# A change to a kernel

A Trainium2 kernel in raw Bass. Each change is traced through the code before it is run; then its result is given, and at the end why.

## The inputs

From the reference program:

~~~python
kernel_name = 'mk_gnn_preln_d4_gnn_r32_772ee2'
~~~

The reference program's inputs, by name, type and shape:

~~~text
x: float32 [3125, 96]
src: int32 [53125]
dst: int32 [53125]
edge_attr_4: float32 [53125, 4]
L0_gnn_W_in: float32 [96, 96]
L0_gnn_b_in: float32 [96]
L0_gnn_gcn_W: float32 [3, 96, 96]
L0_gnn_gcn_b: float32 [3, 96]
L0_gnn_W_out: float32 [96, 96]
L0_gnn_b_out: float32 [96]
L1_gnn_W_node: float32 [96, 96]
L1_gnn_b_node: float32 [96]
L1_gnn_g_node: float32 [96]
L1_gnn_beta_node: float32 [96]
L1_gnn_W_edge: float32 [4, 96]
L1_gnn_b_edge: float32 [96]
L1_gnn_g_edge: float32 [96]
L1_gnn_beta_edge: float32 [96]
L1_gnn_W_msg: float32 [288, 96]
L1_gnn_b_msg: float32 [96]
L1_gnn_g_msg: float32 [96]
L1_gnn_beta_msg: float32 [96]
L2_gnn_W: float32 [96, 96]
L2_gnn_att_src: float32 [96]
L2_gnn_att_dst: float32 [96]
L2_gnn_bias: float32 [96]
L3_gnn_Wl: float32 [96, 96]
L3_gnn_bl: float32 [96]
L3_gnn_Wr: float32 [96, 96]
L3_gnn_gamma: float32 [96]
L3_gnn_beta: float32 [96]
~~~

## The kernel

This version passes the check below. Parts that the changes do not touch are left out, as marked.

~~~python
import concourse.bass as bass
import numpy as np
from concourse import mybir
from contextlib import ExitStack
DT = mybir.dt
ALU = mybir.AluOpType
ACT = mybir.ActivationFunctionType
AX = mybir.AxisListType
N, E, D, DE = 3125, 53125, 96, 4
P = 125
B = N // P
T = E // P
W = 20
NWIN = -(-N // W)
NPAD = N + 1
U = 12
S = -(-(T + NWIN - 1) // U) * U
# ... lines 18 to 21 left out
RC, RR = 5, T // 5
ROUND = 12582912.0
G = 5
NG = B // G
STAT_GROUPS = [(i * 2000, 4, 500) for i in range(26)] + [(52000, 3, 375)]
# ... lines 27 to 29 left out
NCH = T // G
BY_PE = 5
GROUPS = (NCH - BY_PE) // 4
SHARES = ((0, 7), (7, 13), (13, 19), (19, B))
HOT_SLOTS = 14
LENT = 19
LENT_AT = {1: (0, 1, 2), 4: (3,), 6: (4,), 8: (5,)}
ZW = 340
ZERO_GROUPS = T * D // ZW // 5
EDGE_PRODUCTS = 2 * NG + 3 * (len(PB) + 1)
# ... lines 40 to 44 left out
SLOTS = 6
ESLOTS = 3
NEG_SLOPE, SOFTMAX_EPS = 0.2, 1e-16
# ... lines 48 to 53 stand in the diff
    fp32, fp16, bf16, i32, i16, u32 = DT.float32, DT.float16, DT.bfloat16, DT.int32, DT.int16, DT.uint32
    ctx = ExitStack()
    with ctx:
        def sb(name, shape, dt):
            return ctx.enter_context(nc.sbuf_tensor(name, shape, dt))
        def sem(name):
            return ctx.enter_context(nc.semaphore(name))
        def carver(region):
            at = [0]
            def take(lanes, words):
                piece = region[0:lanes, at[0]:at[0] + words]
                at[0] += words
                assert at[0] <= region.shape[1], at[0]
                return piece
# ... lines 68 to 81 stand in the diff
        SETUP = 12600
        X = sb("X", [P, B, D], fp32)
        AR = sb("arena", [128, 9125], fp32)
        ident = sb("ident", [P, P], fp32)
# ... lines 86 to 92 stand in the diff
        lnm = sb("lnm", [P, B], fp32)
        lnv = sb("lnv", [P, B], fp32)
        row_of = sb("row_of", [P, 2, B], i32)
        bn_rows = sb("bn_rows", [P, 2, D], fp32)
# ... lines 97 to 103 stand in the diff
        rows_i = take(1, 2 * T).bitcast(i32).rearrange("p (r t) -> p r t", r=2)
        cols = take(RR, 3 * RC).rearrange("p (r c) -> p r c", r=3)
        e_dst = take(RR, RC * P).bitcast(i32)
        e_src = take(RR, RC * P).bitcast(i32)
        f_q, f_r = take(RR, RC * P), take(RR, RC * P)
        sel = take(RR, RC * S // 2).bitcast(fp16).rearrange("p (c s) -> p c s", c=RC)
        sel_a = take(RR, S // 2).bitcast(fp16)
        tq = take(RR, 4 * RC * P // 2 ).bitcast(fp16).rearrange("p (q c i) -> p q c i", q=4, c=RC)
        wrow = take(P, S)
        trow = take(P, S)
        take = carver(AR)
# ... lines 115 to 117 left out
        slot_table = take(1, S // U * REGS).bitcast(i32).rearrange("p (g r) -> p g r", r=REGS)
        steps_upto = take(1, 2 * P).bitcast(i32)
# ... lines 120 to 122 left out
        run_ring = take(P, 2 * T).bitcast(i32).rearrange("p (r t) -> p r t", r=2)
        node_edge, counted = take(P, 2 * B), take(P, 2 * B)
        run_last = take(P, 1).bitcast(i32)
# ... lines 126 to 132 left out
        onehotR = [words[:, r * (B * W // 2):(r + 1) * (B * W // 2)].bitcast(fp16)
                   for words, n in ((hotsR, 8), (below_words, HOTS - 8)) for r in range(n)]
        def hot(s):
            return s % HOTS
        iota_n = X[:, :, :].rearrange("p b c -> p (b c)").bitcast(i16)[:, 0:3126]
# ... lines 138 to 144 stand in the diff
        Z = take(P, 4 * G * D).rearrange("p (s k c) -> p s k c", s=4, k=G)
        dst_last = take(P, 1).bitcast(i32)
# ... lines 147 to 150 left out
        dst_sb = QB[:, :, :, :].rearrange("p s k c -> p (s k c)")[:, 0:T].bitcast(i32)
# ... lines 152 to 154 left out
        CT_lent = CT[:, LENT:B, 0:N]
        take = carver(CT_words[:, LENT * NPAD // 2:])
        ea = take(DE + 1, 4 * G * P).rearrange("p (s w) -> p s w", s=4)
# ... lines 158 to 166 stand in the diff
        take = carver(AR)
        HS = take(P, B * (D + 1)).rearrange("p (b c) -> p b c", b=B)
# ... lines 169 to 176 left out
        cmax, dst_lin, dst_abs = (take(P, B) for _ in range(3))
        deg = sb("deg", [P, B], fp32)
        valid = sb("valid", [P, B], fp32)
        a_src, a_dst = valid[:, :], dinv[:, :]
        dst_first = sb("dst_first", [P, 1], i32)
        H = AR[0:P, 0:2400].rearrange("p (b c) -> p b c", c=D)
        SPL = AR[0:P, 2400:4800].bitcast(fp16).rearrange("p (s b c) -> p s b c", s=2, c=D)
        SPB = AR[0:P, 2400:4800].bitcast(fp16).rearrange("p (b c) -> p b c", c=2 * D)
        take = carver(AR[:, 4800:6000])
# ... lines 186 to 192 left out
        Y = AR[0:P, 2400:4800].rearrange("p (b c) -> p b c", c=D)
# ... lines 194 to 225 left out
        d_zero = [sem(f"d_zero{k}") for k in range(5)]
        zeros_set = sem("zeros_set")
        nf_stored, nf_back = sem("nf_stored"), sem("nf_back")
        sums_here = [sem(f"sums_here{g}") for g in range(NG)]
# ... lines 230 to 232 left out
        ct_done, ct_stored, ct_back = sem("ct_done"), sem("ct_stored"), sem("ct_back")
        split_p, src_loaded, src_read = sem("split_p"), sem("src_loaded"), sem("src_read")
# ... lines 235 to 242 left out
        ld_idx = sem("ld_idx")
        ld_d = [sem(f"ld_d{k}") for k in range(2)]
        st_s = [sem(f"st_s{k}") for k in range(2)]
        rows_here = [sem(f"rows_here{k}") for k in range(4)]
        pq_ready, p_stored, q_stored, q_first, d_scattered = (
            sem("pq_ready"), sem("p_stored"), sem("q_stored"), sem("q_first"), sem("d_scattered"))
        pre_psum, pre_relu, src_in, z_ready, q_step, s_step, y_done, sq_done, sq_summed, rpart_psum = (
            sem("pre_psum"), sem("pre_relu"), sem("src_in"), sem("z_ready"), sem("q_step"), sem("s_step"), sem("y_done"),
            sem("sq_done"), sem("sq_summed"), sem("rpart_psum"))
        last_idx, tails_hot, lanes_iota = sem("last_idx"), sem("tails_hot"), sem("lanes_iota")
        ld_dst, ld_last, node_part_done, layer_done = sem("ld_dst"), sem("ld_last"), sem("node_part_done"), sem("layer_done")
# ... lines 254 to 256 left out
        def chunks(eng, body):
            for c in range(5):
                body(0, c)
            with eng.Fori(0, (NCH - 9) // 4) as it:
                for c in range(5, 9):
                    body(it, c)
            for c in range(5, 9):
                body((NCH - 9) // 4, c)
        def ring(it, c, n):
            return c % n, it * (4 // n) + c // n
        def gathers_upto(it, c):
            slot, used = ring(it, c, 4)
            if isinstance(it, int) and it == 0 and c < BY_PE:
                return 16 * G * (used + 1)
            return used * (16 * (G - 1)) + 16 * (G - 1) + (32 if slot == 0 else 16)
        def share_at(it, c):
            if isinstance(it, int):
                return (0, c - 1) if it == 0 and 1 <= c < BY_PE else None
            return it + 1, c - BY_PE
        def hot_slot(q, b):
            return b - SHARES[q][0] + q % 2 * (HOT_SLOTS // 2)
        def before(it, c, end=NCH):
            return not isinstance(it, int) or 4 * it + c < end
        ld_edges, ld_rows, ld_w, ld_x, ld_p = sem("ld_edges"), sem("ld_rows"), sem("ld_w"), sem("ld_x"), sem("ld_p")
# ... lines 281 to 283 left out
        dve_chain = sem("dve_chain")
# ... lines 285 to 301 left out
        out_ready, stored = sem("out_ready"), sem("stored")
        block = ctx.enter_context(nc.Block())
        @block.sync
        def _(sp):
# ... lines 306 to 309 left out
            with nc.allow_non_contiguous_dma(reason="the last dst of each run"):
                sp.dma_start(run_last, dst_runs[:, T - 1:T]).then_inc(ld_edges, 16)
            for k in range(8):
# ... lines 313 to 321 stand in the diff
                sp.dma_start(tile, dram).then_inc(ld_e, 16)
            sp.wait_ge(zeros_set, 1)
            sp.wait_ge(attr_ones, 1)
            for i, (e0, tiles, n) in enumerate(STAT_GROUPS):
# ... lines 326 to 328 left out
                    sp.dma_start(attr[32 * t:32 * t + DE, i % 2, 0:n], edge_attr_T[:, e0 + t * n:e0 + t * n + n]).then_inc(ld_attr[i % 2], 16)
                if i in LENT_AT:
# ... lines 331 to 345 stand in the diff
            sp.dma_start(WT[D:128, 2, :], weights_T[10, 0:128 - D]).then_inc(ld_w, 16)
# ... lines 347 to 360 stand in the diff
                sp.dma_start(ea[0:DE, slot, :], edge_attr_T[:, bass.ds(i * (G * P), G * P)]).then_inc(ld_ea[slot], 16)
            def load_dst(it, c):
                slot, i = c % 2, it * 4 + c
                if isinstance(i, int) and i == 0:
                    sp.wait_ge(y_free, 1)
                    sp.wait_ge(d_scattered, 16 * B)
# ... lines 367 to 380 stand in the diff
                if before(it, c + 1):
                    load_dst(it, c + 1)
                if c == BY_PE + 2 and not isinstance(it, int):
                    load_src(it + 2)
                if c == BY_PE - 1:
                    load_src(1)
                if c >= 2:
                    store(it, c - 2)
# ... lines 389 to 397 stand in the diff
            store((NCH - 9) // 4, 8)
# ... lines 399 to 421 stand in the diff
            pool.iota(iota_n, pattern=[[1, 3126]], base=0, channel_multiplier=0).then_inc(pool_consts, 1)
            pool.iota(node_id[:, :], pattern=[[P, B]], base=0, channel_multiplier=1,
# ... lines 424 to 436 left out
            pool.memset(zeros[:, :], 0.0).then_inc(zeros_set, 1)
            pool.wait_ge(win_tables, 2)
            for q in range(2):
                for b in range(B):
# ... lines 441 to 443 left out
                    pool.indirect_dma_start(out=run_ring[:, n % 2, :], out_offset=None, in_=dst_runs,
                                            in_offset=bass.IndirectOffsetOnAxis(ap=row_of[:, q, b:b + 1].bitcast(u32), axis=0)
# ... lines 446 to 452 left out
            for g in range(NG):
                bl = slice(G * g, G * g + G)
                pool.wait_ge(means_known, g + 1)
                pool.tensor_tensor(H[:, bl, :], X[:, bl, :], lnm[:, bl].unsqueeze(2).to_broadcast([P, G, D]), ALU.add).then_inc(means_off, 1)
            pool.wait_ge(last_idx, 1)
            for k in range(5):
                pool.wait_ge(d_zero[k], 16 * ZERO_GROUPS)
            for b in range(B):
                if b % G == 0:
                    pool.wait_ge(prod_used, EDGE_PRODUCTS + b // G + 1)
# ... lines 463 to 475 stand in the diff
                reach(pool, sq_done, i - 3)
                for k in range(G if i < BY_PE else G - 1):
                    pool.indirect_dma_start(out=Z[:, slot, k, :], out_offset=None, in_=P_dram,
                                            in_offset=bass.IndirectOffsetOnAxis(ap=src_idx[:, i * G + k:i * G + k + 1].bitcast(u32), axis=0)
                                            ).then_inc(rows_here[slot], 16)
            pool.wait_ge(sq_summed, NCH)
            pool.iota(iota_f, pattern=[[1, P]], base=0, channel_multiplier=0,
                      allow_small_or_imprecise_dtypes=True).then_inc(lanes_iota, 1)
            for k in range(2):
                pool.wait_ge(st_s[k], 16 * (NCH // 2 + (k == 0)))
            pool.wait_ge(last_idx, 1)
            for b in range(B):
                pool.indirect_dma_start(out=H[:, b, :], out_offset=None, in_=S_dram,
                                        in_offset=bass.IndirectOffsetOnAxis(ap=row_of[:, 1, b:b + 1].bitcast(u32), axis=0)
                                        ).then_inc(sums_here[b // G], 16)
            pool.wait_ge(msg_scale, 1)
            for g in range(NG):
                bl = slice(G * g, G * g + G)
                pool.tensor_tensor(Y[:, bl, :], deg[:, bl].unsqueeze(2).to_broadcast([P, G, D]), bn_rows[:, 0:1, :].to_broadcast([P, G, D]),
                                   ALU.mult).then_inc(shifted, 1)
                pool.wait_ge(shifted, 2 * g + 1)
                pool.tensor_tensor(X[:, bl, :], X[:, bl, :], Y[:, bl, :], ALU.add).then_inc(shifted, 1)
# ... lines 498 to 505 left out
            for g in range(BY_DVE, NG):
                h = H[:, G * g:G * g + G, :]
                pool.tensor_tensor(h, h, bn_rows[:, 1:2, :].to_broadcast([P, G, D]), ALU.mult).then_inc(scaled_by_pool, 1)
                pool.wait_ge(scaled_by_pool, 2 * (g - BY_DVE) + 1)
                pool.tensor_tensor(h, h, bn_rows[:, 0:1, :].to_broadcast([P, G, D]), ALU.add).then_inc(scaled_by_pool, 1)
        @block.vector
        def _(dve):
            chain = [0]
            def link(ins):
                chain[0] += 1
                ins.then_inc(dve_chain, 1)
                dve.wait_ge(dve_chain, chain[0])
# ... lines 518 to 523 left out
            floor_div(r_w1[:, T - 1:T], rows_i[:, 1, T - 1:T], W)
            link(dve.tensor_tensor(r_d[:, 0:T - 1], r_w0[:, 1:T], r_w0[:, 0:T - 1], ALU.subtract))
            link(dve.tensor_tensor(r_d[:, T - 1:T], r_w1[:, T - 1:T], r_w0[:, T - 1:T], ALU.subtract))
# ... lines 527 to 530 left out
            link(dve.tensor_tensor(r_o, r_o, iota_s[0:1, 0:T], ALU.add))
            link(dve.memset(r_next, 30000.0))
            link(dve.tensor_copy(r_next[:, 0:T - 1], r_o[:, 1:T]))
# ... lines 534 to 562 left out
            for h in range(2):
                s = slice(h * HALF, (h + 1) * HALF)
# ... lines 565 to 591 left out
            for g in range(NG):
                bl = slice(G * g, G * g + G)
                dve.tensor_tensor(X[:, bl, :], X[:, bl, :], lnv[:, bl].unsqueeze(2).to_broadcast([P, G, D]), ALU.mult).then_inc(x_normed, 1)
            dve.wait_ge(runs_counted, 2 * B)
            link(dve.tensor_scalar(counted, counted, 0.5, 0.5 * T, ALU.mult, ALU.add))
            link(dve.scalar_tensor_tensor(upto_pos[:, :, :], upto_pos[:, :, :], float(T),
# ... lines 598 to 602 left out
            for own in CT_own:
                link(dve.tensor_tensor(own, own, identb[:, :].unsqueeze(1).to_broadcast([P, own.shape[1], P]), ALU.add))
            dve.engine_nop().then_inc(ct_done, 1)
            n_prod, n_chain, n_ready = [0], [0], [0]
            def over_blocks(v, nb=B):
                return v.unsqueeze(2).to_broadcast([P, nb, D])
            def over_nodes(v, nb=B):
                return v.to_broadcast([P, nb, D])
# ... lines 611 to 614 left out
            def products(use):
                for g in range(NG):
                    dve.wait_ge(prod_psum, n_prod[0] + 1)
                    use(slice(G * g, G * g + G), PO[n_prod[0] % 2][0:P, :, 0:D], g)
                    n_prod[0] += 1
                dve.wait_ge(prod_used, n_prod[0])
            def deviations(bl, nb):
                link(dve.tensor_reduce(lnm[:, bl], X[:, bl, :], AX.X, ALU.add))
                link(dve.tensor_scalar(lnm[:, bl], lnm[:, bl], -1.0 / D, None, ALU.mult))
                link(dve.tensor_tensor(H[:, bl, :], X[:, bl, :], over_blocks(lnm[:, bl], nb), ALU.add))
                link(dve.tensor_tensor(Y[:, bl, :], H[:, bl, :], H[:, bl, :], ALU.mult))
                link(dve.tensor_reduce(lnv[:, bl], Y[:, bl, :], AX.X, ALU.add))
            def layer_norm(known=False):
                if not known:
                    deviations(slice(0, B), B)
                dve.tensor_scalar(lnv[:, :], lnv[:, :], 1.0 / D, LN_EPS, ALU.mult, ALU.add).then_inc(var_ready, 1)
                rsqrt(lnv[:, :])
                for g in range(NG):
                    bl = slice(G * g, G * g + G)
                    ins = dve.scalar_tensor_tensor(H[:, bl, :], H[:, bl, :], 0.0, over_blocks(lnv[:, bl], G), ALU.max, ALU.mult)
                    ins.then_inc(h_ready, 1)
                    n_ready[0] += 1
            def blocks_of(k):
                n0, nn = PB[k]
                return slice(n0 // P, (n0 + nn) // P), nn // P
            def peaks(k):
                bl, nb = blocks_of(k)
                link(dve.tensor_reduce(row_top[:, bl], H[:, bl, :], AX.X, ALU.max))
            def scaled(k):
                bl, nb = blocks_of(k)
                link(dve.tensor_tensor(TMP[k], H[:, bl, :], over_blocks(dinv[:, bl], nb), ALU.mult))
            LATE = len(PB) - 2
            def find_scale():
# ... lines 648 to 656 left out
                link(dve.tensor_scalar(top.bitcast(i32), top.bitcast(i32), EXPONENT, None, ALU.bitwise_and))
# ... lines 658 to 660 left out
            def split(scale, scaled_first):
                reach(dve, agg_psum, len(PB) * n_split[0])
                n_split[0] += 1
                for k in range(len(PB)):
                    bl, nb = blocks_of(k)
                    v = TMP[k] if scaled_first else H[:, bl, :]
# ... lines 667 to 677 left out
            n_prod[0] += NG
# ... lines 679 to 683 left out
            dve.wait_ge(ld_p, 16 * 4)
            for l in range(3):
                find_scale()
# ... lines 687 to 693 stand in the diff
                    dve.wait_ge(prod_used, n_prod[0] + 1)
                    link(dve.tensor_tensor(TMP[k], TMP[k], over_nodes(ROWS[:, l:l + 1, :], nb), ALU.add))
                    ins = dve.scalar_tensor_tensor(H[:, bl, :], TMP[k], 0.0, H[:, bl, :], ALU.max, ALU.add)
# ... lines 697 to 710 left out
            link(dve.tensor_scalar(ecols[:, 3:5], ecols[:, 3:5], 1.0 / E, None, ALU.mult))
# ... lines 712 to 727 left out
            def deviations_summed(g):
                bl = slice(G * g, G * g + G)
                dve.wait_ge(off_squares, g + 1)
                link(dve.tensor_reduce(lnv[:, bl], Y[:, bl, :], AX.X, ALU.add))
            products(to_x)
            deviations_summed(NG - 1)
# ... lines 734 to 740 left out
            def sum_nodes(v, row):
                dve.tensor_reduce(row, v.rearrange("p b c -> p c b"), AX.X, ALU.add).then_inc(y_ready, 1)
                n_bn[0] += 1
                dve.wait_ge(bn_sum, n_bn[0])
            def batch_norm(v, square, gamma, beta, use):
# ... lines 746 to 754 left out
                for g in range(NG):
                    bl = slice(G * g, G * g + G)
# ... lines 757 to 766 left out
            link(dve.tensor_scalar(lnm[:, :], upto_pos[:, 0, :], 1.0, 0.0, ALU.subtract, ALU.max))
            dve.tensor_copy(row_of[:, 1, :], lnm[:, :]).then_inc(last_idx, 1)
# ... lines 769 to 777 stand in the diff
            link(dve.tensor_scalar(lnm[:, :], lnm[:, :], -float(T), None, ALU.mult))
            link(dve.tensor_tensor(lnm[:, :], lnm[:, :], upto_pos[:, 0, :], ALU.add))
# ... lines 780 to 782 left out
            products(copy_to(Y))
            dve.engine_nop().then_inc(pq_ready, 1)
            link(dve.tensor_reduce(top, Y.rearrange("p b c -> p (b c)"), AX.X, ALU.max, apply_absolute_value=True))
# ... lines 786 to 791 left out
            link(dve.tensor_scalar(top.bitcast(i32), top.bitcast(i32), EXPONENT, None, ALU.bitwise_and))
            link(dve.tensor_scalar(p_scales[:, 1:2], top, 2.0 ** -14, None, ALU.mult))
            link(dve.reciprocal(p_scales[:, 0:1], p_scales[:, 1:2]))
            link(dve.tensor_scalar(PH[:, 0, :, :], Y, p_scales[:, 0:1], None, ALU.mult))
# ... lines 796 to 802 stand in the diff
                    dve.wait_ge(src_loaded, g * 16 + 16)
                    reach(dve, src_hots, g * B)
                    if isinstance(g, int):
                        dve.wait_ge(d_scattered, 16 * B)
                    dve.tensor_copy(src_16, src_32).then_inc(src_read, 1)
# ... lines 808 to 812 left out
            def step_q(it, c, k):
                slot, i = c % 2, it * 4 + c
# ... lines 815 to 817 left out
                prev = QB[:, slot, k - 1, :] if k else QB[:, 1 - slot, G - 1, :]
                dve.wait_ge(q_step, i * G + k)
                dve.scalar_tensor_tensor(QB[:, slot, k, :], prev, same[:, bass.ds(i * G + k, 1)], Dr[:, slot, k, :],
                                         ALU.mult, ALU.add).then_inc(q_step, 1)
            def step_s(it, c, k):
                (slot, used), i, y = ring(it, c, 2), it * 4 + c, Z[:, c % 4, k, :]
                if k == 0:
                    dve.wait_ge(y_done, i + 1)
                    reach(dve, st_s[slot], used * 16)
                if isinstance(i, int) and i + k == 0:
                    dve.tensor_copy(SO[:, 0, 0, :], y).then_inc(s_step, 1)
                    return
                prev = SO[:, slot, k - 1, :] if k else SO[:, 1 - slot, G - 1, :]
                dve.wait_ge(s_step, i * G + k)
                dve.scalar_tensor_tensor(SO[:, slot, k, :], prev, same[:, bass.ds(i * G + k, 1)], y,
                                         ALU.mult, ALU.add).then_inc(s_step, 1)
            def edge_step(it, c):
                (slot, used), i, z = ring(it, c, 4), it * 4 + c, Z[:, c % 4, :, :]
# ... lines 836 to 839 left out
                if isinstance(i, int) and i < BY_PE:
                    dve.wait_ge(rows_here[slot], gathers_upto(it, c))
                    dve.tensor_tensor(z, psR[c % 2], z, ALU.add).then_inc(src_in, 1)
                else:
                    dve.tensor_copy(z[:, G - 1, :], psR[c % 2][:, G - 1, :]).then_inc(last_rows, 1)
                    dve.wait_ge(rows_here[slot], gathers_upto(it, c))
                    dve.tensor_tensor(z[:, 0:G - 1, :], psR[c % 2][:, 0:G - 1, :], z[:, 0:G - 1, :], ALU.add).then_inc(src_in, 1)
                    dve.wait_ge(last_rows, i - (BY_PE - 1))
                dve.wait_ge(ld_d[c % 2], ring(it, c, 2)[1] * 16 + 16)
# ... lines 849 to 856 left out
            for k in range(G):
                step_s((NCH - 9) // 4, 8, k)
            mean, scale = bn_rows[:, 0, :], bn_rows[:, 1, :]
            dve.wait_ge(s_step, T)
            dve.wait_ge(sq_summed, NCH)
# ... lines 862 to 867 left out
            dve.wait_ge(st_s[1], 16 * (NCH // 2))
            for b in range(B):
                dve.tensor_scalar(tail_hot[b], iota_f, lnv[:, b:b + 1], None, ALU.is_equal).then_inc(tails_hot, 1)
            def tails(bl, ps, g):
# ... lines 872 to 878 stand in the diff
            link(dve.tensor_scalar(sq_row, sq_row, 1.0 / E, None, ALU.mult))
            for g in range(NG):
                dve.wait_ge(sums_here[g], 16 * G)
                for b in range(G * g, G * g + G):
                    dve.scalar_tensor_tensor(H[:, b, :], H[:, b, :], valid[:, b:b + 1], TAILS[:, b, :], ALU.mult, ALU.add
                                             ).then_inc(block_sums, 1)
            dve.wait_ge(node_sum, 1)
            link(dve.tensor_scalar(mean, PS[0:P, 0:D], 1.0 / E, None, ALU.mult))
# ... lines 887 to 890 left out
            link(dve.tensor_tensor(scale, scale, ROWS[:, 2, :], ALU.mult))
            link(dve.tensor_tensor(msq, mean, scale, ALU.mult))
            dve.tensor_tensor(mean, ROWS[:, 3, :], msq, ALU.subtract).then_inc(msg_scale, 1)
            dve.engine_nop().then_inc(layer_done, 1)
            dve.wait_ge(block_sums, B)
            for g in range(NG):
                bl = slice(G * g, G * g + G)
                link(dve.tensor_tensor(H[:, bl, :], H[:, bl, :], over_nodes(bn_rows[:, 1:2, :], G), ALU.mult))
            def squares_summed(g):
                bl = slice(G * g, G * g + G)
                dve.wait_ge(x_dev_sq, g + 1)
                link(dve.tensor_reduce(lnv[:, bl], Y[:, bl, :], AX.X, ALU.add))
            for g in range(NG):
                bl = slice(G * g, G * g + G)
                dve.wait_ge(shifted, 2 * g + 2)
                link(dve.tensor_tensor(X[:, bl, :], X[:, bl, :], H[:, bl, :], ALU.add))
                link(dve.tensor_reduce(lnm[:, bl], X[:, bl, :], AX.X, ALU.add))
                link(dve.tensor_scalar(lnm[:, bl], lnm[:, bl], -1.0 / D, None, ALU.mult))
                dve.tensor_tensor(H[:, bl, :], X[:, bl, :], over_blocks(lnm[:, bl], G), ALU.add).then_inc(x_dev, 1)
                if g:
                    squares_summed(g - 1)
            squares_summed(NG - 1)
            dve.wait_ge(x_dev, NG)
            layer_norm(known=True)
            dve.wait_ge(ld_p, 16 * 12)
            dve.wait_ge(ld_w, 240)
            link(dve.tensor_copy(W3[:, 0:D], WT[0:D, 0, :]))
            for k in range(2):
                link(dve.tensor_tensor(sq_row[0:D, :], WT[0:D, 0, :], ROWS[0:D, k, :], ALU.mult))
# ... lines 920 to 943 left out
            def greatest(j):
                k, i = STEPS[j]
                n0, nn = DST[k]
# ... lines 947 to 953 stand in the diff
                if i == B - 1:
                    reach(dve, acc_T, k)
                dve.scalar_tensor_tensor(acc[:, 0:nn] if i == B - 1 else side[:, 0:nn], counts, key, side[:, 0:nn],
                                         ALU.min, ALU.max).then_inc(max_step, 1)
            def dst_terms(k):
                n0, nn = DST[k]
                nc_, bl = nn // P, slice(n0 // P, (n0 + nn) // P)
# ... lines 961 to 968 left out
            def weights(j):
# ... lines 970 to 972 left out
                dve.scalar_tensor_tensor(att[:, j % SLOTS, 0:nn], EXPS[j % ESLOTS][:, 0:nn], WEIGHT_BOUND, CT[:, i, n0:n0 + nn],
                                         ALU.min, ALU.mult).then_inc(w_done, 1)
            def normalized(k):
# ... lines 976 to 981 left out
                dve.tensor_tensor(OX[:, 0:nc_, :], OX[:, 0:nc_, :], over_nodes(ROWS[:, 2:3, :], nc_), ALU.add).then_inc(ox_ready, 1)
            def add_attention(k):
                n0, nn = DST[k]
                bl = slice(n0 // P, (n0 + nn) // P)
# ... lines 986 to 1004 left out
            for own in CT_own:
                link(dve.tensor_tensor(own, own, identb[:, :].unsqueeze(1).to_broadcast([P, own.shape[1], P]), ALU.subtract))
# ... lines 1007 to 1009 left out
            for k in range(len(PB)):
                bl, nb = blocks_of(k)
                link(dve.tensor_scalar(SPB[:, bl, 0:D], H[:, bl, :], LN_SCALE, None, ALU.mult))
                dve.scalar_tensor_tensor(SPB[:, bl, D:2 * D], H[:, bl, :], LN_SCALE, SPB[:, bl, 0:D], ALU.mult, ALU.subtract
# ... lines 1014 to 1016 left out
            def own_part(bl, ps, g):
                dve.tensor_tensor(H[:, bl, :], ps, over_nodes(ROWS[:, 3:4, :], G), ALU.add).then_inc(prod_used, 1)
            products(own_part)
            square_row = DEV_SUMS[:, 0, 0:1, :]
            shift_row, mean_row, var_row = ROWS[:, 2:3, :], bn_rows[:, 0:1, :], bn_rows[:, 1:2, :]
            def mean_part(k, bl, nb, ps):
                dve.tensor_tensor(TMP[k], ps, over_blocks(lnm[:, bl], nb), ALU.mult).then_inc(prod_used, 1)
                dve.wait_ge(prod_used, n_prod[0] + 1)
                link(dve.tensor_tensor(H[:, bl, :], TMP[k], H[:, bl, :], ALU.add))
                if k == 0:
                    dve.tensor_reduce(bn_rows[:, 0, :], H[:, bl, :].rearrange("p b c -> p c b"), AX.X, ALU.add).then_inc(range_sum, 1)
# ... lines 1028 to 1030 left out
                link(dve.tensor_tensor(TMP[k], H[:, bl, :], over_nodes(shift_row, nb), ALU.subtract))
# ... lines 1032 to 1038 left out
            dve.wait_ge(ld_p, 16 * 14)
# ... lines 1040 to 1047 left out
            link(dve.tensor_tensor(var_row, var_row, ROWS[:, 0:1, :], ALU.mult))
            link(dve.tensor_tensor(mean_row, mean_row, var_row, ALU.mult))
            dve.tensor_tensor(mean_row, ROWS[:, 1:2, :], mean_row, ALU.subtract).then_inc(scale_ready, 1)
            dve.wait_ge(scale_ready, 1)
            for g in range(NG):
# ... lines 1053 to 1058 left out
                dve.scalar_tensor_tensor(X[:, bl, :], H[:, bl, :], 0.0, X[:, bl, :], ALU.max, ALU.add).then_inc(out_ready, 1)
        @block.tensor
        def _(pe):
# ... lines 1062 to 1094 left out
            for g in range(S // U):
                _, regs = nc.values_load_multi_w_load_instructions(
# ... lines 1097 to 1133 left out
            def feature_matmuls(i):
                _, tiles, n = STAT_GROUPS[i]
# ... lines 1136 to 1250 left out
            def pre(it, c):
                (slot, used), i = ring(it, c, 4), it * 4 + c
                pe.wait_ge(ld_ea[slot], used * 16 + 16)
# ... lines 1254 to 1294 left out
            pe.wait_ge(s_step, T)
# ... lines 1296 to 1371 left out
        def _(act):
# ... lines 1373 to 1377 left out
            def transposes():
                if n_prod[0]:
                    act.wait_ge(prod_psum, n_prod[0])
                for g in range(NG):
# ... lines 1382 to 1385 left out
            def ones_row():
                act.activation(TB[D:D + 1, :], ones[D:D + 1, 0:1].to_broadcast([1, N]), ACT.Copy).then_inc(tb_ones, 1)
            def feature_sums(i):
                _, tiles, n = STAT_GROUPS[i]
# ... lines 1390 to 1411 left out
            def clear(k):
                act.activation(slots[k], ones[0:P, 0:1].to_broadcast([P, B * W]), ACT.Copy, scale=0.0).then_inc(slot_free, 1)
# ... lines 1414 to 1431 left out
            for w in range(NWIN):
                if w % 8 == 0:
                    n = min(8, NWIN - 1 - w)
                    _, upto = nc.values_load_multi_w_load_instructions(
# ... lines 1436 to 1443 left out
                act.activation(CT[:, :, w * W:w * W + n], slots[w % BANKS].rearrange("p (b w) -> p b w", b=B)[:, :, 0:n], ACT.Copy
# ... lines 1445 to 1448 left out
                if n_rows < 2 * B and w >= ROWS_FROM and (w % 3 == 2 or w >= ROWS_DENSE and w % 3 == 0):
                    count_row(n_rows)
# ... lines 1451 to 1457 stand in the diff
                    act.activation(lnv[:, :], lnv[:, :], ACT.Sqrt).then_inc(x_std, 1)
                elif w >= 99 and 2 * (w // 3 - 33) + w % 3 < B:
# ... lines 1460 to 1463 left out
            for g in range(NG):
                act.wait_ge(prod_psum, n_prod[0] + 1)
                act.activation(H[:, G * g:G * g + G, :], PO[n_prod[0] % 2][0:P, :, 0:D], ACT.Relu).then_inc(prod_used, 1)
# ... lines 1467 to 1473 left out
            n_prod[0] += NG
            for g in range(NG):
                act.wait_ge(means_off, g + 1)
                act.activation(Y[:, G * g:G * g + G, :], H[:, G * g:G * g + G, :], ACT.Square).then_inc(off_squares, 1)
# ... lines 1478 to 1484 stand in the diff
                act.activation(NF[:, G * g:G * g + G, :], PO[n_prod[0] % 2][0:P, :, 0:D], ACT.Relu).then_inc(prod_used, 1)
                n_prod[0] += 1
# ... lines 1487 to 1510 left out
            for g in range(NG):
                act.wait_ge(x_dev, g + 1)
                act.wait_ge(shifted, 2 * g + 2)
                act.activation(Y[:, G * g:G * g + G, :], H[:, G * g:G * g + G, :], ACT.Square).then_inc(x_dev_sq, 1)
            n_prod[0] += NG
            root(lnv[:, :])
            transposes()
            n_prod[0] += NG
            def rows_to_sbuf(k):
                nn = DST[k][1]
                reach(act, att_added, B * (k - 1))
                for n, (r, row) in enumerate(((1, abs_row), (0, lin_row))):
                    act.wait_ge(row_psum, 2 * k + n + 1)
                    act.activation(dst_rows[:, k % 2, r, 0:nn], row[:, 0:nn], ACT.Copy).then_inc(row_sbuf, 1)
# ... lines 1525 to 1566 left out
            for k, (n0, nn) in enumerate(PB):
                act.wait_ge(agg_psum, n_agg[0] + 1)
                reach(act, prod_psum, n_prod[0] + NG + k - 1)
# ... lines 1570 to 1573 left out
def layout(i):
    def c(a):
        return np.ascontiguousarray(a)
    zeros = np.zeros(D, np.float32)
    gcn = "L0_gnn_gcn_"
    weights = [i["L0_gnn_W_in"].T, *(i[gcn + "W"][k].T for k in range(3)), i["L0_gnn_W_out"].T, i["L1_gnn_W_node"],
# ... lines 1580 to 1584 left out
    return dict(x=c(i["x"]), dst_tiles=c(i["dst"].reshape(T, P)), src_tiles=c(i["src"].reshape(T, P)),
                dst_lanes=c(i["dst"].reshape(T, P).T), dst_runs=c(i["dst"].reshape(P, T)),
                src_runs=c(i["src"].reshape(P, T)),
                src_last_steps=c(i["src"].reshape(P, T).T[G - 1::G].reshape(1, NCH * P)[:, np.r_[0:NCH * P, 0:4 * P]]),
# ... lines 1589 to 1602 left out
~~~

## The check

Each version is built for the chip and then run in the instruction-level simulator with its race detector on. The run must end, and the outputs must be finite and agree with the reference within bounds. A version can fail by a data race, a semaphore race, a deadlock, NaN or inf, wrong values, a read of memory that it has not written, or a refusal by the build. The simulator fills memory that was never written with NaN and refuses most reads of bytes that still belong to an earlier tile.

## Change 1, to the kernel above

~~~diff
--- before.py
+++ after.py
@@ -48,6 +48,8 @@
 EXPONENT = 0x7F800000
 LN_SCALE = 4096.0
 BY_DVE = 3
+LANES = (slice(0, 120), slice(120, 125))
+FULL = 128
 ROWS_FROM, ROWS_DENSE = 14, 137
 def build_program(nc, x, dst_tiles, src_tiles, dst_lanes, dst_runs, src_runs, src_last_steps, edge_attr_T, weights_T,
                   weights_msg_edge, edge_W, edge_cols, bias_rows, out):
@@ -68,14 +70,15 @@
             return take
         P_dram = nc.dram_tensor("src_part", [N, D], fp32).ap()
         Q_dram = nc.dram_tensor("dst_part", [N, D], fp32).ap()
-        F_dram = nc.dram_tensor("dst_part_at_first_edge", [E, D], fp32).ap()
-        S_dram = nc.dram_tensor("running_sums", [E, D], fp32).ap()
+        F_dram = nc.dram_tensor("dst_part_at_first_edge", [FULL * T, D], fp32).ap()
+        S_dram = nc.dram_tensor("running_sums", [FULL * T, D], fp32).ap()
         NF_dram = nc.dram_tensor("node_part", [N, D], fp32).ap()
         CT_dram = nc.dram_tensor("lent_counts", [P, B - LENT, N], fp16).ap()
-        F_runs = F_dram.rearrange("(p j) c -> p j c", p=P)
-        S_runs = S_dram.rearrange("(p j) c -> p j c", p=P)
-        CT = sb("counts_T", [P, B, NPAD], fp16)
-        CT_words = CT[:, :, :].rearrange("p b n -> p (b n)").bitcast(fp32)
+        F_runs = F_dram.rearrange("(p j) c -> p j c", p=FULL)
+        S_runs = S_dram.rearrange("(p j) c -> p j c", p=FULL)
+        CT_all = sb("counts_T", [FULL, B, NPAD], fp16)
+        CT = CT_all[0:P, :, :]
+        CT_words = CT_all[:, :, :].rearrange("p b n -> p (b n)").bitcast(fp32)
         NWORDS = B * NPAD // 2
         CT_own = [CT[:, :, :].rearrange("p b n -> p (b n)")[:, 0:(B - 1) * (NPAD + P)].rearrange("p (b w) -> p b w", b=B - 1)[:, :, 0:P],
                   CT[:, B - 1:B, (B - 1) * P:B * P]]
@@ -86,7 +89,8 @@
         identb = sb("identb", [P, P], bf16)
         ones = sb("ones", [P, P], fp32)
         WT = sb("weights", [128, 8, D], fp32)
-        ROWS = sb("node_row_params", [P, 4, D], fp32)
+        ROWS_all = sb("node_row_params", [FULL, 4, D], fp32)
+        ROWS = ROWS_all[0:P, :, :]
         node_id = sb("node_id", [P, B], fp32)
         upto_pos = sb("edges_upto", [P, 2, B], fp32)
         dinv = sb("dinv", [P, B], fp32)
@@ -97,7 +101,7 @@
         W3 = sb("W3", [D, D + 2], fp32)
         eW = sb("eW", [96 + DE + 1, D], fp32)
         ecols = sb("ecols", [D, 6], fp32)
-        zeros = sb("zeros", [P, ZW], fp32)
+        zeros = sb("zeros", [FULL, ZW], fp32)
         esum = sb("esum", [D, 2, len(STAT_GROUPS)], fp32)
         take = carver(CT_words[:, NWORDS - SETUP:NWORDS])
         rows = take(1, 8 * T).rearrange("p (r t) -> p r t", r=8)
@@ -138,7 +142,8 @@
         take = carver(AR)
         take(P, 4 * G * P)
         squares = take(P, G * P)
-        SO, Dr = (take(P, 2 * G * D).rearrange("p (s k c) -> p s k c", s=2, k=G) for _ in range(2))
+        SO_all, Dr_all = (take(FULL, 2 * G * D).rearrange("p (s k c) -> p s k c", s=2, k=G) for _ in range(2))
+        SO, Dr = SO_all[0:P], Dr_all[0:P]
         same = take(P, T)
         QB = take(P, 2 * G * D).rearrange("p (s k c) -> p s k c", s=2, k=G)
         take(P, 4 * G)
@@ -158,9 +163,10 @@
         RE = take(D, 2 * G * P).rearrange("p (s w) -> p s w", s=2)
         PH = take(P, B * D).bitcast(fp16).rearrange("p (s b c) -> p s b c", s=2, c=D)
         src_idx = take(P, T).bitcast(i32)
-        NF = CT_words[:, NWORDS - B * D:].rearrange("p (b c) -> p b c", c=D)
+        NF = CT_words[0:P, NWORDS - B * D:].rearrange("p (b c) -> p b c", c=D)
         by_pe = take(D, 500)
-        src_32 = take(P, 500).bitcast(i32)
+        src_32_all = take(FULL, 500).bitcast(i32)
+        src_32 = src_32_all[0:P, :]
         src_16 = take(P, 250).bitcast(i16)
         src_hot = [w.bitcast(fp16) for w in [AR[0:P, 250 * r:250 * r + 250] for r in range(HOT_SLOTS - 4)] + [take(P, 250) for _ in range(4)]]
         p_scales = sb("p_scales", [P, 2], fp32)
@@ -313,9 +319,10 @@
                 sp.dma_start(WT[0:D, k, :], weights_T[k]).then_inc(ld_w, 16)
             sp.dma_start(WT[D:D + 1, :, :], bias_rows[0:8].rearrange("(o k) c -> o k c", o=1)).then_inc(ld_w, 16)
             sp.wait_ge(runs_below_sum, 1)
-            sp.dma_start(X[:, :, :], x.rearrange("(b p) c -> p b c", p=P)).then_inc(ld_x, 16)
+            for lanes in LANES:
+                sp.dma_start(X[lanes, :, :], x.rearrange("(b p) c -> p b c", p=P)[lanes]).then_inc(ld_x, 16)
             for k, row in enumerate((11, 12, 13, 4)):
-                sp.dma_start(ROWS[:, k, :], bias_rows[row:row + 1, :].to_broadcast([P, D])).then_inc(ld_p, 16)
+                sp.dma_start(ROWS_all[:, k, :], bias_rows[row:row + 1, :].to_broadcast([FULL, D])).then_inc(ld_p, 16)
             for t in range(4):
                 sp.dma_start(eW[32 * t:32 * t + DE + 1, :], edge_W).then_inc(ld_e, 16)
             for dram, tile in ((edge_cols, ecols[:, 0:2]), (weights_msg_edge, W3[:, 0:D])):
@@ -331,15 +338,17 @@
                     if i == 1:
                         sp.wait_ge(ct_done, 1)
                     for b in LENT_AT[i]:
-                        sp.dma_start(CT_dram[:, b, :], CT_lent[:, b, :]).then_inc(ct_stored, 16)
+                        for lanes in LANES:
+                            sp.dma_start(CT_dram[lanes, b, :], CT_lent[lanes, b, :]).then_inc(ct_stored, 16)
                 if i == 3:
                     sp.wait_ge(hT_psum, NG)
-                    sp.dma_start(X[:, :, :], x.rearrange("(b p) c -> p b c", p=P)).then_inc(ld_x, 16)
+                    for lanes in LANES:
+                        sp.dma_start(X[lanes, :, :], x.rearrange("(b p) c -> p b c", p=P)[lanes]).then_inc(ld_x, 16)
                 if 0 <= i - 2 < ZERO_GROUPS:
                     for t in range(5):
                         reach(sp, d_zero[t], 16 * (i - 2))
                         w0 = (5 * (i - 2) + t) * ZW
-                        sp.dma_start(F_dram.rearrange("(p j) c -> p (j c)", p=P)[:, w0:w0 + ZW], zeros[:, :]).then_inc(d_zero[t], 16)
+                        sp.dma_start(F_dram.rearrange("(p j) c -> p (j c)", p=FULL)[:, w0:w0 + ZW], zeros[:, :]).then_inc(d_zero[t], 16)
             sp.wait_ge(layer_done, 1)
             for k in range(3):
                 sp.dma_start(WT[0:D, k, :], weights_T[8 + k]).then_inc(ld_w, 16)
@@ -347,14 +356,18 @@
             for lanes in (W_low[0:64, :], W_low[64:128, :]):
                 sp.dma_start(lanes, weights_T[10, 128 - D:D]).then_inc(ld_w, 16)
             for k in range(4):
-                sp.dma_start(ROWS[:, k, :], bias_rows[14 + k:15 + k, :].to_broadcast([P, D])).then_inc(ld_p, 16)
-            sp.dma_start(dst_sb, dst_runs).then_inc(ld_dst, 16)
+                sp.dma_start(ROWS_all[:, k, :], bias_rows[14 + k:15 + k, :].to_broadcast([FULL, D])).then_inc(ld_p, 16)
+            for lanes in LANES:
+                sp.dma_start(dst_sb[lanes], dst_runs[lanes]).then_inc(ld_dst, 16)
             sp.wait_ge(pq_ready, 1)
-            sp.dma_start(Q_dram.rearrange("(b p) c -> p b c", p=P), H).then_inc(q_stored, 16)
+            for lanes in LANES:
+                sp.dma_start(Q_dram.rearrange("(b p) c -> p b c", p=P)[lanes], H[lanes]).then_inc(q_stored, 16)
             sp.wait_ge(pq_ready, 2)
-            sp.dma_start(P_dram.rearrange("(b p) c -> p b c", p=P), Y).then_inc(p_stored, 16)
+            for lanes in LANES:
+                sp.dma_start(P_dram.rearrange("(b p) c -> p b c", p=P)[lanes], Y[lanes]).then_inc(p_stored, 16)
             sp.wait_ge(ea_ones, 1)
-            sp.dma_start(src_idx, src_runs).then_inc(ld_idx, 16)
+            for lanes in LANES:
+                sp.dma_start(src_idx[lanes], src_runs[lanes]).then_inc(ld_idx, 16)
             def load_attr(it, c):
                 (slot, used), i = ring(it, c, 4), it * 4 + c
                 reach(sp, pre_psum, i - 3)
@@ -367,14 +380,14 @@
                     with nc.allow_non_contiguous_dma(reason="the last dst of each run"):
                         sp.dma_start(dst_last, dst_runs[:, T - 1:T]).then_inc(ld_last, 16)
                 reach(sp, z_ready, i - 1)
-                sp.dma_start(Dr[:, slot, :, :], F_runs[:, bass.ds(i * G, G), :]).then_inc(ld_d[slot], 16)
+                sp.dma_start(Dr_all[:, slot, :, :], F_runs[:, bass.ds(i * G, G), :]).then_inc(ld_d[slot], 16)
             def store(it, c):
                 i = it * 4 + c
                 sp.wait_ge(s_step, i * G + G)
-                sp.dma_start(S_runs[:, bass.ds(i * G, G), :], SO[:, c % 2, :, :]).then_inc(st_s[c % 2], 16)
+                sp.dma_start(S_runs[:, bass.ds(i * G, G), :], SO_all[:, c % 2, :, :]).then_inc(st_s[c % 2], 16)
             def load_src(g):
                 reach(sp, src_read, g)
-                sp.dma_start(src_32, src_last_steps[:, bass.ds(g * (4 * P) + BY_PE * P, 4 * P)].to_broadcast([P, 4 * P])).then_inc(src_loaded, 16)
+                sp.dma_start(src_32_all, src_last_steps[:, bass.ds(g * (4 * P) + BY_PE * P, 4 * P)].to_broadcast([FULL, 4 * P])).then_inc(src_loaded, 16)
             def traffic(it, c):
                 if before(it, c + 3):
                     load_attr(it, c + 3)
@@ -389,9 +402,10 @@
             for c in range(3):
                 load_attr(0, c)
             sp.wait_ge(prod_used, EDGE_PRODUCTS + 3 * NG + 1)
-            sp.dma_start(NF_dram.rearrange("(b p) c -> p b c", p=P), NF).then_inc(nf_stored, 16)
+            for lanes in LANES:
+                sp.dma_start(NF_dram.rearrange("(b p) c -> p b c", p=P)[lanes], NF[lanes]).then_inc(nf_stored, 16)
             load_dst(0, 0)
-            sp.wait_ge(nf_stored, 16)
+            sp.wait_ge(nf_stored, 32)
             load_src(0)
             chunks(sp, traffic)
             store((NCH - 9) // 4, 7)
@@ -399,23 +413,27 @@
             sp.wait_ge(src_loaded, 16 * (GROUPS + 1))
             sp.wait_ge(src_hots_used, GROUPS * B)
             sp.wait_ge(rpart_psum, NCH)
-            sp.dma_start(NF, NF_dram.rearrange("(b p) c -> p b c", p=P)).then_inc(nf_back, 16)
+            for lanes in LANES:
+                sp.dma_start(NF[lanes], NF_dram.rearrange("(b p) c -> p b c", p=P)[lanes]).then_inc(nf_back, 16)
             sp.wait_ge(node_part_done, 1)
             for b in range(2):
-                sp.dma_start(CT_lent[:, b, :], CT_dram[:, b, :]).then_inc(ct_back, 16)
+                for lanes in LANES:
+                    sp.dma_start(CT_lent[lanes, b, :], CT_dram[lanes, b, :]).then_inc(ct_back, 16)
             sp.wait_ge(layer_done, 2)
             for k, row in enumerate((18, 19, 20, 9)):
-                sp.dma_start(ROWS[:, k, :], bias_rows[row:row + 1, :].to_broadcast([P, D])).then_inc(ld_p, 16)
+                sp.dma_start(ROWS_all[:, k, :], bias_rows[row:row + 1, :].to_broadcast([FULL, D])).then_inc(ld_p, 16)
             for b in range(2, B - LENT):
-                sp.dma_start(CT_lent[:, b, :], CT_dram[:, b, :]).then_inc(ct_back, 16)
+                for lanes in LANES:
+                    sp.dma_start(CT_lent[lanes, b, :], CT_dram[lanes, b, :]).then_inc(ct_back, 16)
             sp.wait_ge(layer_done, 3)
             for k in range(2):
-                sp.dma_start(ROWS[:, k, :], bias_rows[21 + k:22 + k, :].to_broadcast([P, D])).then_inc(ld_p, 16)
+                sp.dma_start(ROWS_all[:, k, :], bias_rows[21 + k:22 + k, :].to_broadcast([FULL, D])).then_inc(ld_p, 16)
             for g in range(NG):
                 sp.wait_ge(out_ready, g + 1)
-                sp.dma_start(out.rearrange("(b p) c -> p b c", p=P)[:, G * g:G * g + G, :], X[:, G * g:G * g + G, :]
-                             ).then_inc(stored, 16)
-            sp.wait_ge(stored, 16 * NG)
+                for lanes in LANES:
+                    sp.dma_start(out.rearrange("(b p) c -> p b c", p=P)[lanes, G * g:G * g + G, :], X[lanes, G * g:G * g + G, :]
+                                 ).then_inc(stored, 16)
+            sp.wait_ge(stored, 32 * NG)
         @block.gpsimd
         def _(pool):
             pool.iota(iota_s, pattern=[[1, S]], base=0, channel_multiplier=0).then_inc(pool_consts, 1)
@@ -463,13 +481,13 @@
                 pool.indirect_dma_start(out=F_dram, out_offset=bass.IndirectOffsetOnAxis(ap=row_of[:, 0, b:b + 1].bitcast(u32), axis=0),
                                         in_=H[:, b, :], in_offset=None, bounds_check=E - 1, oob_is_err=False
                                         ).then_inc(d_scattered, 16)
-            pool.wait_ge(q_stored, 16)
+            pool.wait_ge(q_stored, 32)
             pool.wait_ge(q_step, 1)
             pool.indirect_dma_start(out=QB[:, 0, 0, :], out_offset=None, in_=Q_dram,
                                     in_offset=bass.IndirectOffsetOnAxis(ap=dst_first[:, :].bitcast(u32), axis=0)).then_inc(q_first, 16)
-            pool.wait_ge(p_stored, 16)
+            pool.wait_ge(p_stored, 32)
             pool.wait_ge(prod_psum, EDGE_PRODUCTS + 3 * NG + 1)
-            pool.wait_ge(ld_idx, 16)
+            pool.wait_ge(ld_idx, 32)
             for i in range(NCH):
                 slot = i % 4
                 reach(pool, s_step, (i - 3) * G)
@@ -687,7 +705,7 @@
                 split(half_scale, True)
                 link(dve.tensor_scalar(dinv_unscaled, dinv[:, :], unscale, None, ALU.mult))
                 if l == 1:
-                    dve.wait_ge(ld_x, 32)
+                    dve.wait_ge(ld_x, 64)
                     link(dve.tensor_tensor(X[:, :, :], X[:, :, :], over_nodes(ROWS[:, 3:4, :]), ALU.add))
                 def conv(k, bl, nb, ps):
                     dve.tensor_tensor(TMP[k], ps, over_blocks(dinv_unscaled[:, bl], nb), ALU.mult).then_inc(prod_used, 1)
@@ -769,9 +787,10 @@
             dve.wait_ge(last_idx, 1)
             products(copy_to(H))
             dve.engine_nop().then_inc(pq_ready, 1)
-            dve.wait_ge(ct_stored, 16 * (B - LENT))
+            dve.wait_ge(ct_stored, 32 * (B - LENT))
             dve.memset(ea, 1.0).then_inc(ea_ones, 1)
-            dve.wait_ge(ld_dst, 16)
+            link(dve.memset(SO_all[96:FULL], 0.0))
+            dve.wait_ge(ld_dst, 32)
             link(dve.tensor_copy(dst_first[:, :], dst_sb[:, 0:1]))
             dve.tensor_tensor(same[:, 1:T], dst_sb[:, 1:T], dst_sb[:, 0:T - 1], ALU.is_equal).then_inc(q_step, 1)
             floor_div(lnm[:, :], upto_pos[:, 0, :], T)
@@ -796,7 +815,7 @@
             link(dve.scalar_tensor_tensor(PH[:, 1, :, :], Y, p_scales[:, 0:1], PH[:, 0, :, :], ALU.mult, ALU.subtract))
             dve.engine_nop().then_inc(split_p, 1)
             n_prod[0] += NG
-            dve.wait_ge(p_stored, 16)
+            dve.wait_ge(p_stored, 32)
             dve.engine_nop().then_inc(y_free, 1)
             def hots_of(g, q):
                 if q == 0:
@@ -872,7 +891,8 @@
                 dve.tensor_copy(TAILS[:, bl, :], ps).then_inc(prod_used, 1)
             products(tails)
             dve.wait_ge(ld_p, 16 * 8)
-            dve.wait_ge(nf_back, 16)
+            dve.wait_ge(nf_back, 32)
+            dve.wait_ge(st_s[0], 16 * (NCH // 2 + 1))
             batch_norm(NF, Y, ROWS[:, 0:1, :], ROWS[:, 1:2, :],
                        use=lambda bl: link(dve.tensor_tensor(X[:, bl, :], X[:, bl, :], NF[:, bl, :], ALU.add)))
             dve.engine_nop().then_inc(node_part_done, 1)
@@ -947,7 +967,7 @@
                 counts, key = CT[:, i, n0:n0 + nn], a_src_key[:, i:i + 1]
                 reach(dve, max_step, j)
                 if j == LENT:
-                    dve.wait_ge(ct_back, 16 * (B - LENT))
+                    dve.wait_ge(ct_back, 32 * (B - LENT))
                 if i == 0:
                     dve.tensor_scalar(side[:, 0:nn], counts, key, None, ALU.min).then_inc(max_step, 1)
                     return
@@ -1451,7 +1471,7 @@
                     n_rows += 1
                 elif w < 3 * B and w % 3 < 2:
                     if w == 0:
-                        act.wait_ge(ld_x, 16)
+                        act.wait_ge(ld_x, 32)
                     moment_of_x(w // 3, w % 3)
                 elif w == 97:
                     act.wait_ge(x_var, 1)
@@ -1478,7 +1498,7 @@
             root(lnv[:, :])
             transposes()
             n_prod[0] += 2 * NG + 1
-            act.wait_ge(ct_stored, 16 * (B - LENT))
+            act.wait_ge(ct_stored, 32 * (B - LENT))
             for g in range(NG):
                 act.wait_ge(prod_psum, n_prod[0] + 1)
                 act.wait_ge(prod_used, n_prod[0])
~~~

### Trace

**Step 1, the hunks in order.**
- Constants `LANES` (0:120, 120:125) and `FULL = 128`.
- `F_dram`, `S_dram` grow to 128·425 = 54400 rows; `F_runs`, `S_runs` use p=128. `CT_all` has 128 lanes, `CT` is lanes 0:125, `CT_words` spans 128.
- `ROWS_all` 128 lanes, `ROWS` its 0:125.
- `zeros` 128 lanes.
- `SO_all`, `Dr_all` carved with 128 lanes from `AR`.
- `NF` gets `0:P`; `src_32_all` has 128 lanes.
- SP: `x` loads split (`ld_x`), `ROWS_all` broadcasts (`ld_p`), `CT_dram` stores split (`ct_stored`), zeroing of F over 128 lanes (`d_zero`).
- SP: `dst_sb`, Q, P, `src_idx` split (`ld_dst`, `q_stored`, `p_stored`, `ld_idx`); `Dr_all`, `SO_all`, `src_32_all` whole; NF, `ct_back`, `out` split.
- Waits doubled on pool, DVE, ACT and SP. DVE adds a memset of `SO_all[96:FULL]` and a wait on `st_s[0]`.

**Step 2, DRAM layout of F and S.** With 54400 rows and `p=FULL`, j is still 425, so lane p starts at row 425p as before. Lanes 125 to 127 hold rows 53125 to 54399. The scatter keeps `bounds_check=E - 1`, that is 53124, so it stays in the first 125 lanes. Gathers of S use `row_of[:, 1]`, whose run rows belong to real edges. No row moves.

**Step 3, are F's extra rows written before `Dr_all` reads them?** `ZERO_GROUPS` = 425·96/340/5 = 24, times 5 gives 120 pieces; 120·340 = 40800 = 425·96 words per lane. The last piece is i-2 = 23, t = 4: w0 = 119·340 = 40460, end 40800. The source is `zeros[:, :]`, filled by `pool.memset(zeros[:, :], 0.0)`, which follows the tile to 128 lanes, and SP waits `zeros_set`. Pool waits `d_zero[k]` at 16·24 before scattering, and `load_dst` at i = 0 waits `d_scattered` 16·B. So every byte has landed before the first read.

**Step 4, where the new lanes of SO and Dr lie.** In `AR`: 2500 words, then squares to 3125, SO 3125 to 4085, Dr 4085 to 5045. `region[0:lanes]` with 128 is legal because the arena has 128 lanes. Word counts are unchanged, so the carver assertion is not touched. Widening a tile to 128 lanes adds no bytes per partition.

**Step 5, does the store read unwritten SO lanes?** `store` reads `SO_all[:, c % 2, :, :]`, lanes 125:128 included; `step_s` writes only 0:125. The writer is `link(dve.memset(SO_all[96:FULL], 0.0))`, both slots, 32 lanes from 96. DVE then goes on to `s_step` increments, and `store` waits `s_step` i·5+5, so the memset precedes the first DMA read. Can something refill those lanes in between? `copy_to(Y)` writes `AR[0:P, 2400:4800]`, lanes below 125; the slots of `src_hot` in `AR` are `AR[0:P, ...]` too. The zeros survive.

**Step 6, does that memset destroy live data on lanes 96 to 124?** Words 3125 to 4085 are inside Y and SPL. At that point `products(copy_to(H))` is finished and `products(copy_to(Y))` comes later; Y's squares were read by `deviations_summed` after `off_squares`, through `link`. The Q store and scatter read H, words 0 to 2400, clear of the memset. A question is TB, whose ones row sits at lane D = 96. Its allocation line is left out. The printed carves of H, Y and the 4800:6000 piece leave exactly 3125 words from 6000 to 9125, which matches N, but its address is not printed. In any case the same words were about to be overwritten by Y on lanes 0:125 while the following products still use TB, so TB cannot lie there. The memset is linked, so the later DVE write of Y on the same bytes is ordered.

**Step 7, Dr loads.** Load i into slot i%2 waits `reach(z_ready, i - 1)`. DVE waits `ld_d[c % 2]` at its full count before using Dr, so load i-2 has landed when load i is issued. For the extra lanes this also orders write after write; at i = 2, 3 and 84 the same relation holds. No other printed user touches lanes 125:128 there in this phase.

**Step 8, split loads and their counts.** The Trainium skill on DMA warns that with two DMAs in flight on a shared semaphore a wait for the first one's count can pass before its data has landed, since partial counts mix.
- `ld_x`: first pair 32, ACT waits 32; the second pair is issued only after `hT_psum`; DVE waits 64.
- `ct_stored`: `LENT_AT` lists blocks 0 to 5, 12 DMAs, 192 = 32·6, both printed waits.
- `ld_dst`, `ld_idx`, `q_stored`, `p_stored` twice 32 in all: every printed wait reads 32.
- `nf_stored` 32 on SP, `nf_back` 32 on DVE.
- `ct_back`: 4 plus 8 DMAs = 192, waited at `j == LENT`.
- `stored`: 10 DMAs, 160 = 32·5.
- `ld_p` keeps one DMA per row, so 64, 128, 192 and 224 stand.
Each wait is at the total then issued, so no mixed increments can meet it. Waits in left-out lines cannot be checked.

**Step 9, is the H store finished before `src_hot` overwrites H?** The DVE printed lines wait `p_stored` and `d_scattered` but not `q_stored`; pool waits `q_stored` 32 before the QB gather that raises `q_first`. Lines 808 to 812 and 815 to 817, which may close this, are left out. The change keeps the same structure with both pieces counted, but whether an unseen `q_stored` wait exists cannot be told.

**Step 10, src and NF.** `src_32_all` receives a broadcast of [128, 500] from one DRAM row; `load_src(0)` follows `wait_ge(nf_stored, 32)`, so NF bytes under it are already saved. NF returns after `src_loaded` 16·(GROUPS+1), GROUPS = (85-5)/4 = 20, one DMA per group, unchanged. The lanes 125:128 of `CT_all` carry nothing else printed, and `CT` is cut to 0:P, so element arithmetic such as `CT_own` sees 125 lanes and the same row.

**Step 11, the added wait.** `st_s[0]` at 16·(85//2 + 1) = 16·43. Even chunks 0 to 84 are 43 stores, the last issued by `store((NCH - 9) // 4, 8)` before SP blocks on later semaphores. It is reachable, and it orders batch_norm's writes of Y after the last SO read. That closes a deadlock worry.

**Step 12, operand rules.** A memset from lane 96 over 32 lanes stays in one quadrant, fp32. DMA slices at lane 120 use dim 0 only. Slices on both sides have equal shapes, for example `out...[lanes, G*g:G*g+G, :]` against `X[lanes, ...]`.

**Step 13, weighing.** No printed line yields a fault. The riskiest new access is the 128-lane read of `SO_all`, closed by the linked memset of lanes 96:128. What remains is a stale count or full-width `CT_words` use in unseen lines. The forecast is that the version passes.

Verdict before the run: it passes the check (chance of passing: 84 in 100).

### Result

The version passed the check. It also gave the right result on a Trainium2 chip.

## Why change 1 passed

A near version failed with a data race:

~~~text
RaceCondition: Single-core race (core 0)
WRITE(arena) without proper synchronization with prior op READ(arena) that updates st_s0 to 688, but this WRITE only waited on st_s0 >= 672. The prior op is SDMA packets on HWDGE queue of SP (qSPDynamicHW) engines 0,1,2,3,4,5,6,7,8,9,10,11,12,13,14,15 (#563 on engine 0).
Prior Instruction I-670 :  SP DMACopy wait:S[s_step]>=425 out=[dt.float32@running_sums_set+40320:[[40800, 128], [1, 480]]] in=[dt.float32@arena_set+3125:[[9125, 128], [1, 480]]] queue=qSPDynamicHW mode=Copy oob_is_err=True cce_op=AluOpType.bypass single_packet=False ant_dge_precooked=True  update:S[st_s0]+=16
[cut]
~~~

From that version to this one:

~~~diff
--- before.py
+++ after.py
@@ -893,4 +893,5 @@
             dve.wait_ge(ld_p, 16 * 8)
             dve.wait_ge(nf_back, 32)
+            dve.wait_ge(st_s[0], 16 * (NCH // 2 + 1))
             batch_norm(NF, Y, ROWS[:, 0:1, :], ROWS[:, 1:2, :],
                        use=lambda bl: link(dve.tensor_tensor(X[:, bl, :], X[:, bl, :], NF[:, bl, :], ALU.add)))
~~~

The narrow place is the last running-sums store. It reads `SO_all` slot 0, arena words 3125 to 3604, while `batch_norm(NF, Y, ...)` is given `Y`, words 2400 to 4799, as scratch. The added `dve.wait_ge(st_s[0], 16 * (NCH // 2 + 1))` waits for 43 stores, 688. Without it the near version's DVE had only 672, which is `used * 16` with used = 42 from `step_s` at chunk 84. The message names that store (`I-670`, `st_s0` to 688, engines 0 to 15). The printed part does not name the writing instruction, likely a write of `Y` in `batch_norm`.

The kernel before the change had no such wait. What likely protected it is `nf_back`. By the Trainium skill on DMA, k is the largest number up to 16 that divides the slowest dim of both sides, and an engine's semaphore increment comes after its earlier writes. A 125-lane store and a 125-lane reload of NF both use k = 5 on the same lowest engines, so `nf_back` covered the store. Now the store has 128 lanes and k = 16, while the NF reloads have 120 and 5 lanes, k = 15 and 5. Engine 15 is covered by neither. The rule is from the skill page; its use by the checker is inferred from the message.

The trace in hindsight. The forecast was right. Step 11 decided it: 85//2 + 1 = 43, 43·16 = 688, last store chunk 76 + 8 = 84, so the wait is reachable and orders `Y` after the last SO read. It did not see why the wait had become necessary: the engine counts went from 5 and 5 to 16 against 15 and 5. Step 13 then named the memset-covered read of `SO_all` as riskiest, where the near run shows the store's completion to be the sharper risk. Step 6 on TB's place, step 9 on a `q_stored` wait and step 8 on unseen waits rested on left-out lines; the pass settles these for the checker, and the chip result was right too.

To carry over. When a change alters the lane count of an HWDGE DMA, recompute k for it and for any later DMA whose semaphore was standing in for its completion. If the later one uses fewer engines, its count does not cover the first DMA on the engines left out; a wait on the first DMA's own full count, as here, does.
